# A change to a kernel

A Trainium2 kernel in raw Bass. Each change is traced through the code before it is run; then its result is given, and at the end why.

## The inputs

From the reference program:

~~~python
kernel_name = 'mk_xattn_ffn_d1_seqx_r2_35db0b'
~~~

The reference program's inputs, by name, type and shape:

~~~text
x: float32 [8, 1024, 512]
ctx_1024: float32 [8, 64, 512]
L0_xattn_ln_l_w: float32 [512]
L0_xattn_ln_l_b: float32 [512]
L0_xattn_ln_c_w: float32 [512]
L0_xattn_ln_c_b: float32 [512]
L0_xattn_Wq: float32 [512, 1024]
L0_xattn_Wkv: float32 [512, 2048]
L0_xattn_Wo: float32 [1024, 512]
L0_xattn_bo: float32 [512]
L0_ffn_clip_x: float32 [1]
L0_ffn_clip_down: float32 [1]
L0_ffn_w_gate: float32 [1408, 512]
L0_ffn_w_up: float32 [1408, 512]
L0_ffn_w_down: float32 [512, 1408]
~~~

## The kernel

This version passes the check below. Parts that the changes do not touch are left out, as marked.

~~~python
import numpy as np
import concourse.bass as bass
import concourse.mybir as mybir
from contextlib import ExitStack
fp32 = mybir.dt.float32
fp16 = mybir.dt.float16
bf16 = mybir.dt.bfloat16
i32 = mybir.dt.int32
ALU = mybir.AluOpType
ACT = mybir.ActivationFunctionType
AX = mybir.AxisListType
P = 128
NB, NTOK, D = 8, 1024, 512
SEQ, H, DH = 64, 16, 64
INNER = H * DH
FF = 1408
GT = 512
NG = NB * NTOK // GT
TT = GT // P
DC = D // P
IC = INNER // P
KT = 8
KS = SEQ // KT
FT = FF // P
NCTX = NB * SEQ
EPS = 1e-5
CLIP = 11.0
QMAX = 127.0
MAGIC = 1.5 * 2.0 ** 23
# ... lines 30 to 51 left out
def wait_apart(eng, sem, v, passed):
    if not isinstance(v, int):
        eng.wait_ge(sem, v)
        eng.sem_inc(passed)
    elif v > 0:
# ... lines 57 to 66 left out
def constants(nc, sems, keep, vecs):
    ln_l_w, ln_l_b, bo, clip_x, clip_down = vecs
    with ExitStack() as ctx:
# ... lines 70 to 95 left out
        def _(dve):
# ... lines 97 to 101 left out
            nc.vector.tensor_scalar(keep.head_cols[:], heads16[:, 0:H], 1.0 / PROB_GAIN, None, ALU.mult)
# ... lines 103 to 108 left out
            nc.vector.tensor_scalar(keep.clips[:], keep.clips[:], 1.0 / QMAX, None, ALU.mult)
        @block.scalar
        def _(act):
            act.wait_ge(loaded, 5 * 16)
            nc.scalar.activation(keep.clips[:], keep.clips[:], ACT.Exp, scale=-1.0).then_inc(sig, 1)
        @block.tensor
        def _(pe):
            pe.wait_ge(made, 5)
            nc.tensor.transpose(heads16[:, 0:H], keep.head_rows[:], keep.ident32[0:H, 0:H]).then_inc(gready, 1)
# ... lines 118 to 121 left out
def weights(nc, sems, keep, ctx_in, ln_c_w, ln_c_b, wq, wkv, wo, w_gate, w_up, kv_d, wq_d):
    with ExitStack() as ctx:
        sb = lambda n, s, d: ctx.enter_context(nc.sbuf_tensor(n, s, d))
# ... lines 125 to 143 left out
        qb = sb("q_bias", [P, IC], fp32)
        qbd = sb("q_bias_diag", [P, IC * H], fp32)
        sbr = sb("score_bias_rows", [H, NCTX], fp32)
        sel = sb("score_bias_sel", [P, NCTX], fp32)
        C, WK, WV, WQ, WO, K, V = range(7)
        sc = sb("operand_scales", [P, 7, 2], fp32)
# ... lines 150 to 157 left out
        misc = ctx.enter_context(nc.psum_tensor("misc", [P, 512], fp32))
# ... lines 159 to 161 left out
        scale_of = [sem(f"aw_scale{k}") for k in range(7)]
        hi = [sem(f"aw_hi{k}") for k in range(7)]
        lo = [sem(f"aw_lo{k}") for k in range(7)]
        biases, bias_rows, bias_all, rows_out = sem("aw_biases"), sem("aw_bias_rows"), sem("aw_bias_all"), sem("aw_rows_out")
        qb_ready = sem("aw_qb_ready")
        c_turned, c_kept, q_turned, q_kept = sem("aw_c_turned"), sem("aw_c_kept"), sem("aw_q_turned"), sem("aw_q_kept")
        kv_ready, kv_taken, kv_stored = sem("aw_kv_ready"), sem("aw_kv_taken"), sem("aw_kv_stored")
        rows_known, rows_scaled, quantised = sem("ffn_rows_known"), sem("ffn_rows_scaled"), sem("ffn_quantised")
        f_turned, f_kept, f_stored = sem("ffn_turned_ready"), sem("ffn_kept"), sem("ffn_stored")
        magic_set, c_centred, c_normed = sem("magic_set"), sem("aw_c_centred"), sem("aw_c_normed")
        kvT = w1[:, :, :, :].rearrange("p k c n -> p k (c n)").rearrange("p k (c n) -> p k c n", n=NCTX)
        kv16 = w16[:, :, :, :, :].rearrange("p k a c n -> p k (a c n)").rearrange("p k (b a c s) -> p k b a c s", b=NB, a=2, s=SEQ)
        srcs = [w_gate.rearrange("(t p) d -> p t d", p=P), w_up.rearrange("(t p) d -> p t d", p=P)]
        def piece_view(piece, buf):
# ... lines 176 to 181 stand in the diff
        def _(sp):
            def load_piece(piece):
                w, k0, nk = FFN_PIECES[piece]
                if piece >= 2:
                    sp.wait_ge(quantised, piece - 1)
                sp.dma_start(piece_view(piece, raw[:, piece % 2]), srcs[w][:, k0:k0 + nk]).then_inc(ld_f[piece % 2], 16)
            def store_ffn(w):
                sp.wait_ge(f_kept, FT * (w + 1))
                sp.dma_start(wq_d[w], turned[:]).then_inc(f_stored, 16)
            def store_kv(kind):
                sp.wait_ge(hi[K + kind], IC)
                sp.wait_ge(lo[K + kind], IC)
                sp.dma_start(kv_d[:, :, kind].rearrange("b p n -> p b n"),
                             kv16[:, kind].rearrange("p b a c s -> p b (a c s)")).then_inc(kv_stored, 16)
            sp.dma_start(cx[:], ctx_in.rearrange("b s d -> (b s) d").rearrange("(t p) d -> p t d", p=P)).then_inc(ld_c, 16)
            for k, v in enumerate((ln_c_w, ln_c_b)):
                sp.dma_start(cnorm[:, k], v.rearrange("(a n) -> a n", a=1).broadcast_to((P, D))).then_inc(ld_norm, 16)
            wk = wkv.rearrange("(c p) (k n) -> k p c n", p=P, k=2)
            sp.dma_start(w2[:], wq.rearrange("(c p) n -> p c n", p=P)).then_inc(ld_q, 16)
            sp.dma_start(w1[:, 0], wk[0]).then_inc(ld_k, 16)
            sp.dma_start(w1[:, 1], wk[1]).then_inc(ld_v, 16)
            load_piece(0)
            load_piece(1)
            sp.wait_ge(hi[WQ], DC)
            sp.wait_ge(lo[WQ], DC)
            sp.wait_ge(biases, 1)
            sp.dma_start(w2[:, :, :].rearrange("p c n -> p (c n)").rearrange("p (c n) -> p c n", c=IC),
                         wo.rearrange("(c p) n -> p c n", p=P)).then_inc(ld_o, 16)
            load_piece(2)
# ... lines 211 to 218 stand in the diff
        def _(pool):
            nc.gpsimd.memset(magic[:], MAGIC).then_inc(magic_set, 1)
            pool.wait_ge(ld_norm, 32)
            for t in range(TT):
                pool.wait_ge(c_centred, t + 1)
                nc.gpsimd.tensor_tensor(cx[:, t], cx[:, t], cnorm[:, 0], ALU.mult).then_inc(c_normed, 1)
                pool.wait_ge(c_normed, 2 * t + 1)
                nc.gpsimd.tensor_tensor(cx[:, t], cx[:, t], cnorm[:, 1], ALU.add).then_inc(c_normed, 1)
            def over_partitions(k):
                pool.wait_ge(all_max, k + 1)
                nc.gpsimd.partition_all_reduce(ag[:, k:k + 1], am[:, k:k + 1], P, bass.bass_isa.ReduceOp.max).then_inc(gathered, 1)
            for k in range(7):
                over_partitions(k)
        @block.vector
        def _(dve):
# ... lines 234 to 239 left out
            def operand_scale(k):
                n = order.index(k)
                scale, inv = sc[:, k, 0:1], sc[:, k, 1:2]
                dve.wait_ge(gathered, n + 1)
                do(nc.vector.tensor_scalar(inv, ag[:, n:n + 1], 2.0 ** -100, None, ALU.max))
                do(nc.vector.tensor_scalar(inv.bitcast(i32), inv.bitcast(i32), 0x7F800000, None, ALU.bitwise_and))
                do(nc.vector.reciprocal(scale, inv))
                nc.vector.tensor_scalar(inv, inv, 2.0 ** -OPER_TOP, None, ALU.mult).then_inc(scale_of[k], 1)
                nc.vector.tensor_scalar(scale, scale, 2.0 ** OPER_TOP, None, ALU.mult).then_inc(scale_of[k], 1)
                dve.wait_ge(scale_of[k], 2)
            def f_range(piece):
                w, k0, nk = FFN_PIECES[piece]
                scale, inv = keep.row_scale[:, w, k0:k0 + nk], row_inv[:, w, k0:k0 + nk]
                dve.wait_ge(ld_f[piece % 2], 16 * (piece // 2 + 1))
                do(nc.vector.tensor_reduce(scale, piece_view(piece, raw[:, piece % 2]), AX.X, ALU.max, apply_absolute_value=True))
                do(nc.vector.tensor_scalar(scale, scale, 1.0 / QMAX, None, ALU.mult))
                nc.vector.reciprocal(inv, scale).then_inc(rows_known, 1)
            def f_round(piece):
                n = FFN_PIECES[piece][2] * D
                dve.wait_ge(rows_scaled, tiles_before(piece + 1))
                if piece > 0:
                    dve.wait_ge(f_turned, tiles_before(piece))
                nc.vector.tensor_scalar(quant[:, 0:n], raw[:, piece % 2, 0:n], MAGIC, QMAX, ALU.subtract, ALU.min).then_inc(quantised, 1)
# ... lines 263 to 269 left out
            for t in range(TT):
                nc.vector.tensor_scalar(cx[:, t, :], cx[:, t, :], cmv[:, t, 0:1], cr[:, t:t + 1], ALU.subtract, ALU.mult).then_inc(c_centred, 1)
# ... lines 272 to 280 left out
            operand_scale(WK)
            operand_scale(C)
            do(nc.vector.tensor_tensor(kv_back[:, 0:1], sc[:, C, 1:2], sc[:, WK, 1:2], ALU.mult))
            operand_scale(WQ)
            nc.vector.tensor_scalar(wcol[:, 1], wcol[:, 0], sc[:, WQ, 0:1], None, ALU.mult).then_inc(scale_of[WQ], 1)
            dve.wait_ge(hi[C], 1)
            nc.vector.scalar_tensor_tensor(c16[:, 1], cx[:], sc[:, C, 0:1], c16[:, 0], ALU.mult, ALU.subtract).then_inc(lo[C], 1)
            def weight_low(kind):
                for c in range(DC):
                    dve.wait_ge(hi[WK + kind], c + 1)
                    nc.vector.scalar_tensor_tensor(w16[:, kind, 1, c], w1[:, kind, c], sc[:, WK + kind, 0:1], w16[:, kind, 0, c],
                                                   ALU.mult, ALU.subtract).then_inc(lo[WK + kind], 1)
# ... lines 293 to 296 left out
            operand_scale(WV)
            do(nc.vector.tensor_tensor(kv_back[:, 1:2], sc[:, C, 1:2], sc[:, WV, 1:2], ALU.mult))
            dve.wait_ge(scale_of[WQ], 3)
            for c in range(DC):
                dve.wait_ge(hi[WQ], c + 1)
                nc.vector.scalar_tensor_tensor(q16[:, 1, c], w2[:, c], wcol[:, 1, c:c + 1], q16[:, 0, c],
                                               ALU.mult, ALU.subtract).then_inc(lo[WQ], 1)
            weight_low(1)
            dve.wait_ge(biases, 1)
            do(nc.vector.memset(qbd[:], 0.0))
            do(nc.vector.tensor_scalar(qb[:], misc[:, 0:IC], DH ** -0.5, None, ALU.mult))
            nc.vector.tensor_copy(qbd[0:64, 0:IC * H:H + 2], qb[0:64, :]).then_inc(qb_ready, 1)
            nc.vector.tensor_copy(qbd[64:128, 1:IC * H:H + 2], qb[64:128, :]).then_inc(qb_ready, 1)
            f_round(0)
            f_range(1)
            def kv_range(kind):
                dve.wait_ge(kv_taken, IC * (kind + 1))
                amax_of(kvT[:, kind].rearrange("p c n -> p (c n)"), K + kind)
            def kv_low(kind):
                for c in range(IC):
                    dve.wait_ge(hi[K + kind], c + 1)
                    sv = kvT[:, kind, c, :].rearrange("p (b s) -> p b s", b=NB)
# ... lines 319 to 342 stand in the diff
                                       keep.own_row[:].rearrange("p (a s) -> p a s", a=1).broadcast_to((P, NCTX // KS, KS)),
                                       ALU.mult))
            nc.vector.tensor_reduce(keep.score_bias[:], sel[:].rearrange("p (n s) -> p n s", s=KS), AX.X, ALU.add)
            do(nc.vector.tensor_tensor(keep.score_scale[:], sc[:, WQ, 1:2], sc[:, K, 1:2], ALU.mult))
            do(nc.vector.tensor_scalar(keep.score_scale[:], keep.score_scale[:], 1.0 / (LN_GAIN * FOLD_GAIN), None, ALU.mult))
            do(nc.vector.tensor_tensor(keep.out_scale[:], sc[:, WO, 1:2], sc[:, V, 1:2], ALU.mult))
            do(nc.vector.tensor_scalar(keep.out_scale[:], keep.out_scale[:], 1.0 / (PROB_GAIN * FOLD_GAIN), None, ALU.mult))
            nc.vector.reciprocal(keep.out_unscale[:], keep.out_scale[:])
        @block.scalar
        def _(act):
            def f_scale(piece):
                w, k0, nk = FFN_PIECES[piece]
                act.wait_ge(rows_known, piece + 1)
                for k in range(nk):
                    at = piece_view(piece, raw[:, piece % 2])[:, k]
                    nc.scalar.activation(at, at, ACT.Identity, scale=row_inv[:, w, k0 + k:k0 + k + 1], bias=magic[:]).then_inc(rows_scaled, 1)
            def f_keep(first, last):
                for n in range(first, last):
                    act.wait_ge(f_turned, n + 1)
                    if n == FT:
                        act.wait_ge(f_stored, 16)
                    dst = turned[:, :].rearrange("p (c i) -> p c i", c=DC)[:, :, (n % FT) * P:(n % FT + 1) * P]
                    nc.scalar.activation(dst, tf[n % 2][:, 0:D].rearrange("p (c n) -> p c n", c=DC), ACT.Copy).then_inc(f_kept, 1)
            def weight_high(kind):
                act.wait_ge(scale_of[WK + kind], 2)
                for c in range(DC):
                    nc.scalar.activation(w16[:, kind, 0, c], w1[:, kind, c], ACT.Copy, scale=sc[:, WK + kind, 0:1]).then_inc(hi[WK + kind], 1)
            def take_kv(n):
                kind, c = n // IC, n % IC
# ... lines 372 to 374 left out
                nc.scalar.activation(kvT[:, kind, c, :], ps[n % 3][:], ACT.Copy, scale=kv_back[:, kind:kind + 1]).then_inc(kv_taken, 1)
            def kv_high(kind, chunks=range(IC)):
                act.wait_ge(scale_of[K + kind], 2)
                act.wait_ge(kv_ready, IC * (kind + 1))
                for c in chunks:
                    nc.scalar.activation(kv16[:, kind, :, 0, c, :], kvT[:, kind, c, :].rearrange("p (b s) -> p b s", b=NB),
                                         ACT.Copy, scale=sc[:, K + kind, 0:1]).then_inc(hi[K + kind], 1)
            act.wait_ge(scale_of[C], 2)
            nc.scalar.activation(c16[:, 0], cx[:], ACT.Copy, scale=sc[:, C, 0:1]).then_inc(hi[C], 1)
            weight_high(0)
            for u in range(2 * TT):
                act.wait_ge(c_turned, u + 1)
                nc.scalar.activation(cT[:, u // TT, :, (u % TT) * P:(u % TT + 1) * P],
                                     tp[u % 2][:, 0:D].rearrange("p (c n) -> p c n", c=DC), ACT.Copy).then_inc(c_kept, 1)
            act.wait_ge(magic_set, 1)
            def q_keep(u0):
                for u in range(u0, u0 + 2):
                    act.wait_ge(q_turned, u + 1)
                    nc.scalar.activation(keep.wqT16[:, u // IC, u % IC, :], tp[u % 2][:, 0:D], ACT.Copy).then_inc(q_kept, 1)
            act.wait_ge(scale_of[WQ], 3)
            for c in range(DC):
                nc.scalar.activation(q16[:, 0, c], w2[:, c], ACT.Copy, scale=wcol[:, 1, c:c + 1]).then_inc(hi[WQ], 1)
            take_kv(0)
            take_kv(1)
            weight_high(1)
            take_kv(2)
            f_scale(0)
            for n in range(3, 8):
                take_kv(n)
            f_scale(1)
# ... lines 405 to 421 stand in the diff
        @block.tensor
        def _(pe):
            def turn_ffn(first, last):
                for n in range(first, last):
                    piece = max(q for q in range(len(FFN_PIECES)) if tiles_before(q) <= n)
                    k = n - tiles_before(piece)
                    pe.wait_ge(quantised, piece + 1)
                    if n >= 2:
                        pe.wait_ge(f_kept, n - 1)
                    for c in range(DC):
                        ins = nc.tensor.transpose(tf[n % 2][:, c * P:(c + 1) * P], piece_view(piece, quant)[:, k, c * P:(c + 1) * P],
                                                  keep.ident_b[:])
                    ins.then_inc(f_turned, 1)
            def product(n):
                kind = n // IC
                if n % IC == 0:
                    pe.wait_ge(hi[WK + kind], DC)
                    pe.wait_ge(lo[WK + kind], DC)
                if n >= 3:
                    pe.wait_ge(kv_taken, n - 2)
                for c in range(DC):
                    w = slice((n % IC) * P, (n % IC + 1) * P)
# ... lines 444 to 447 left out
            for n in range(IC):
                for c in range(DC):
                    ins = nc.tensor.matmul(misc[:, n:n + 1], w2[:, c, n * P:(n + 1) * P], keep.cols[:, 1, c:c + 1],
                                           start=(c == 0), stop=(c == DC - 1))
            ins.then_inc(biases, 1)
            for u in range(2 * TT):
                pe.wait_ge((hi, lo)[u // TT][C], 1)
# ... lines 455 to 459 left out
            pe.wait_ge(c_kept, 2 * TT)
            def turn_q(u0):
                pe.wait_ge(lo[WQ], DC)
                pe.wait_ge(hi[WQ], DC)
                for u in range(u0, u0 + 2):
                    if u >= 2:
                        pe.wait_ge(q_kept, u - 1)
                    for c in range(DC):
                        w = slice((u % IC) * P, (u % IC + 1) * P)
                        ins = nc.tensor.transpose(tp[u % 2][:, c * P:(c + 1) * P], q16[:, u // IC, c, w], keep.ident_h[:])
                    ins.then_inc(q_turned, 1)
            for n in range(IC):
                product(n)
# ... lines 473 to 485 stand in the diff
            turn_ffn(FT + 6, 2 * FT)
def attention(nc, sems, keep, x_in, kv_d, fold_d, x1_d):
    with ExitStack() as ctx:
        sb = lambda n, s, d: ctx.enter_context(nc.sbuf_tensor(n, s, d))
        sem = sems
        x = sb("x", [P, 4, TT, D], fp32)
        E = sb("E", [P, KT, GT], fp32)
        p16 = sb("p16", [P, 2, 2, KT, GT], fp16)
        yT = sb("yT", [P, 2, 2, DC, GT], fp16)
        y = sb("y", [P, 2, D], fp32)
        y16 = sb("y16", [P, 2, TT, D], fp16)
        esum = sb("esum", [P, GT], fp32)
        rtok = sb("rtok", [P, TT, H], fp32)
        rexp = sb("rexp", [P, TT, H, KS], fp32)
# ... lines 500 to 502 left out
        kvb = sb("kvb", [P, 2, 2, IC, SEQ], fp16)
        bd = sb("bd", [P, 2, 2, IC, KT, 2, KS], fp16)
# ... lines 505 to 535 left out
        def wait(eng, s, v):
            if not isinstance(v, int) or v > 0:
                eng.wait_ge(s, v)
        def first(b):
            return isinstance(b, int) and b == 0
# ... lines 541 to 547 left out
        def _(sp):
# ... lines 549 to 555 left out
            def spill_fold(b, k):
                wait_apart(sp, v_lo, 8 * b + 2 * k + 2, passed)
                if k == 0:
                    wait_apart(sp, fold_loaded, 16 * IC * b, passed)
                sp.dma_start(fold_d[k].rearrange("a p q n -> p a q n"), stage[:, k]).then_inc(fold_spilled[k], 16)
            def load_fold(b):
                for k in range(4):
                    wait_apart(sp, fold_spilled[k], 16 * b + 16, passed)
                for q in range(IC):
# ... lines 565 to 599 left out
        def _(pool):
# ... lines 601 to 616 left out
            def add_up(g):
                for t in range(1, KT):
# ... lines 619 to 622 left out
                    elif t > 1:
# ... lines 624 to 646 left out
        def _(act):
            def keep_yT(g, j, t):
# ... lines 649 to 651 left out
                nc.scalar.activation(yT[:, j, :, :, t * P:(t + 1) * P],
                                     pt[:, :, :].rearrange("p a (c n) -> p a c n", c=DC), ACT.Copy).then_inc(yT_kept, 1)
            def fold_keys(b):
                for u in range(8):
                    act.wait_ge(m_psum, 8 * b + u + 1)
                    nc.scalar.activation(M2[:, 0, u // 2, :, u % 2, :], ring[u % 4][:].rearrange("p (t u) -> p t u", t=KT),
                                         ACT.Copy, scale=FOLD_GAIN).then_inc(m_hi, 1)
            def fold_values(b, q):
# ... lines 660 to 662 left out
                nc.scalar.activation(stage[:, q // 2, 0, q % 2], ring[q % 4][:], ACT.Copy, scale=FOLD_GAIN).then_inc(v_hi, 1)
            def exp(b, g, even, t):
# ... lines 665 to 669 left out
                nc.scalar.activation(E[:, t], ring[t % 4][:], ACT.Exp, scale=keep.score_scale[:], bias=sbias[:, t:t + 1]).then_inc(exps, 1)
            def high(g, j, t):
# ... lines 672 to 674 left out
                nc.scalar.activation(p16[:, j, 0, t], E[:, t], ACT.Copy).then_inc(prob_hi, 1)
            def rescale(g, slot):
                act.wait_ge(x_biased, g + 1)
                nc.scalar.activation(x[:, slot], x[:, slot], ACT.Copy, scale=keep.out_unscale[:]).then_inc(x_scaled, 1)
# ... lines 679 to 684 left out
            def batch(b, u, par, more):
                nc.scalar.activation(sbias[:], keep.score_bias[:, bass.ds(8 * b, 8)], ACT.Copy).then_inc(bias_moved, 1)
# ... lines 687 to 711 left out
        def _(dve):
# ... lines 713 to 731 left out
            def split_rows(g, slot, ts=range(TT)):
                for t in ts:
                    nc.vector.tensor_scalar(y[:, t % 2], x[:, slot, t], mv[:, t, 0:1], rs[:, t:t + 1], ALU.subtract, ALU.mult).then_inc(ln_y, 1)
# ... lines 735 to 739 left out
                    nc.vector.tensor_tensor(y16[:, 1, t], y[:, t % 2], y16[:, 0, t], ALU.subtract).then_inc(y_split, 1)
            def fold_keys(b):
                for u in range(8):
                    dve.wait_ge(m_hi, 8 * b + u + 1)
                    nc.vector.scalar_tensor_tensor(M2[:, 1, u // 2, :, u % 2, :], ring[u % 4][:].rearrange("p (t u) -> p t u", t=KT),
                                                   FOLD_GAIN, M2[:, 0, u // 2, :, u % 2, :], ALU.mult, ALU.subtract).then_inc(m_lo, 1)
            def fold_values(b, qs=range(8)):
                for q in qs:
                    dve.wait_ge(v_hi, 8 * b + q + 1)
                    nc.vector.scalar_tensor_tensor(stage[:, q // 2, 1, q % 2], ring[q % 4][:], FOLD_GAIN, stage[:, q // 2, 0, q % 2],
                                                   ALU.mult, ALU.subtract).then_inc(v_lo, 1)
# ... lines 751 to 753 left out
            def invert(g):
                dve.wait_ge(dens, g + 1)
                nc.vector.reciprocal(rtok[:].rearrange("p t h -> p (t h)"), pd[:, 0:TT * H]).then_inc(rdens, 1)
                dve.wait_ge(rdens, 2 * g + 1)
                nc.vector.tensor_copy(rexp[:], rtok[:].rearrange("p t (h a) -> p t h a", a=1).broadcast_to((P, TT, H, KS))).then_inc(rdens, 1)
# ... lines 759 to 763 left out
            def low(g, j, t):
                dve.wait_ge(prob_hi, 8 * g + t + 1)
                nc.vector.tensor_tensor(p16[:, j, 1, t], E[:, t], p16[:, j, 0, t], ALU.subtract).then_inc(prob_lo, 1)
# ... lines 767 to 859 left out
        def _(pe):
# ... lines 861 to 880 left out
            def denominators(g):
                pe.wait_ge(sums, 7 * g + 7)
                wait(pe, prob, 8 * g)
                for t in range(TT):
                    ins = nc.tensor.matmul(pd[:, t * H:(t + 1) * H], esum[:, t * P:(t + 1) * P], keep.head_cols[:], start=True, stop=True)
# ... lines 886 to 891 left out
            def fold_keys(b):
                pe.wait_ge(bd_ready, 8 * b + 4)
                for u in range(8):
# ... lines 895 to 900 left out
                    for q in range(4):
                        pair = 4 * half + q
                        w = slice(c * P, (c + 1) * P)
                        ins = split_products(nc, out[:, :, q, :], keep.wqT16[:, 0, pair, w], keep.wqT16[:, 1, pair, w],
                                             bdf[:, pair, :].rearrange("p (t s) -> p t s", t=KT),
                                             bdf[:, IC + pair, :].rearrange("p (t s) -> p t s", t=KT), True, True)
                    ins.then_inc(m_psum, 1)
            def fold_values(b, q):
# ... lines 909 to 914 left out
                split_products(nc, ring[q % 4][:], bdf[:, 2 * IC + q, :], bdf[:, 3 * IC + q, :],
                               keep.wo16[:, 0, q], keep.wo16[:, 1, q], True, True).then_inc(v_psum, 1)
            def output(g, j, b, t):
                if t == 0 and j == 0:
                    pe.wait_ge(fold_loaded, 16 * IC * (b + 1))
# ... lines 920 to 962 left out
def ffn(nc, sems, keep, wq_d, w_down, x1_d, h_d, out):
    with ExitStack() as ctx:
        sb = lambda n, s, d: ctx.enter_context(nc.sbuf_tensor(n, s, d))
        sem = sems
        w = sb("w", [P, 3, FT * D], bf16)
        gate_scale = sb("gate_scale", [P, FT], fp32)
        rowq = sb("rowq", [P, NG * TT], fp32)
        rtmp = sb("rtmp", [P, NG * TT], fp32)
        rvar = sb("rvar", [P, NG * TT], fp32)
        far = sb("far", [P, NG * TT], fp32)
        one = sb("one", [P, 8], fp32)
        hscale = sb("hscale", [P, FT], fp32)
        hmax = sb("hmax", [P, FT], fp32)
        hmax_g = sb("hmax_g", [P, FT], fp32)
        down = sb("down", [P, D], fp32)
# ... lines 978 to 983 stand in the diff
        xqT = sb("xqT", [P, 2, DC, GT], bf16)
        sg = sb("sg", [P, 4, GT], fp32)
# ... lines 986 to 992 stand in the diff
        wg = w[:, 0].rearrange("p (c i) -> p c i", c=DC)
        wu = w[:, 1].rearrange("p (c i) -> p c i", c=DC)
        wd = w[:, 2].rearrange("p (t n) -> p t n", t=FT)
        passed = sem("passed_f")
        w_loaded = [sem(f"w_loaded{k}") for k in range(3)]
        d_known, d_scaled, d_rounded, d_turned, d_kept, d_diag, d_spread = (
            sem("d_known"), sem("d_scaled"), sem("d_rounded"), sem("d_turned"), sem("d_kept"), sem("d_diag"), sem("d_spread"))
        step, range_in, range_all = sem("f_step"), sem("range_in"), sem("range_all")
        a_loaded = [sem("a_loaded0"), sem("a_loaded1")]
        x_step, x_rounded, x_turned, x_kept = sem("x_step"), sem("x_rounded"), sem("x_turned"), sem("x_kept")
        gates, ups, silus, hs, reaches, hmaxs = sem("gates"), sem("ups"), sem("silus"), sem("hs"), sem("reaches"), sem("hmaxs")
        h_stored = [sem("h_stored0"), sem("h_stored1")]
# ... lines 1005 to 1011 left out
        NPAIR = NG // 2
        PAIR = 2 * FT
        TURN_AT = (6, 7, 8, 9)
# ... lines 1015 to 1017 left out
        def wait(eng, s, v):
            if not isinstance(v, int) or v > 0:
                eng.wait_ge(s, v)
        def over_pairs(eng, pair):
            pair(0, True, (0, 1), True)
            with eng.Fori(1, NPAIR - 2) as b:
                pair(b, True, (0, 1), True)
            pair(NPAIR - 2, True, (2, 3), False)
            pair(NPAIR - 1, False, (0, 1), False)
        def over_quads(eng, quad):
            quad(0, True)
            with eng.Fori(1, NG // 4 - 1) as i:
                quad(i, True)
            quad(NG // 4 - 1, False)
# ... lines 1032 to 1040 stand in the diff
        @block.sync
        def _(sp):
            def load_a(g, j, b):
                wait_apart(sp, x_rounded, 2 * b - 1 + j, passed)
                sp.dma_start(xa[:, j], x1_d[g]).then_inc(a_loaded[j], 16)
            def load_h(i, k):
                wait_apart(sp, h_rounded, 2 * (4 * i + k - 3), passed)
                sp.dma_start(hb[:, (2 + k) % 4], h_d[group_at(i, k)]).then_inc(h_loaded[(2 + k) % 4], 16)
            def load_r(i, k):
                slot = (2 + k) % 4
                wait_apart(sp, out_stored[slot], 16 * i, passed)
                sp.dma_start(xa[:, slot], x1_d[group_at(i, k)]).then_inc(r_loaded[slot], 16)
            load_a(0, 0, 0)
# ... lines 1054 to 1056 left out
            sp.dma_start(draw, w_down.rearrange("(c p) i -> p c i", p=P)).then_inc(w_loaded[2], 16)
            def up_pair(b, more, slots, store):
                for j in range(2):
                    if more:
                        load_a(2 * b + 2 + j, j, b + 1)
                    if store:
                        wait_apart(sp, hs, FT * (2 * b + j + 1), passed)
                        sp.dma_start(h_d[2 * b + j], hb[:, slots[j]]).then_inc(h_stored[j], 16)
# ... lines 1065 to 1069 left out
            for j in range(2):
                sp.wait_ge(h_stored[j], 16 * (NPAIR - 2))
            def down_quad(i, more):
                for k in range(4):
                    if more:
                        load_h(i + 1, k)
                    wait_apart(sp, added, 4 * (4 * i + k) + 4, passed)
                    slot = (2 + k) % 4
                    sp.dma_start(og[group_at(i, k)], xa[:, slot]).then_inc(out_stored[slot], 16)
                    if k == 0:
                        load_r(i, 3)
                    elif more:
                        load_r(i + 1, k - 1)
            over_quads(sp, down_quad)
            for k in range(4):
                sp.wait_ge(out_stored[k], 16 * NG // 4)
        @block.gpsimd
# ... lines 1087 to 1095 stand in the diff
                    pool.wait_ge(r_loaded[slot], 16 * i + 16)
                    for t in range(TT):
                        pool.wait_ge(down_taken, 4 * q + t + 1)
                        nc.gpsimd.tensor_tensor(xa[:, slot, t], xa[:, slot, t], sg[:, t], ALU.add).then_inc(added, 1)
            over_quads(pool, down_quad)
        @block.scalar
        def _(act):
            def keep_x(g, j, t):
                act.wait_ge(x_turned, 4 * g + t + 1)
                if t == 0:
                    wait(act, ups, FT * (g - 1))
                nc.scalar.activation(xqT[:, j, :, t * P:(t + 1) * P], px[t % 2][:, 0:D].rearrange("p (c n) -> p c n", c=DC),
                                     ACT.Copy).then_inc(x_kept, 1)
            def silu(b, m):
                n = PAIR * b + m
                act.wait_ge(gates, n + 1)
                wait(act, hs, n - since(m, 4) + 1)
                nc.scalar.activation(sg[:, m % 4], pg[m % 2][:], ACT.Silu, scale=gate_scale[:, m % FT:m % FT + 1]).then_inc(silus, 1)
            act.wait_ge(scales_ready, 1)
            act.wait_ge(magic_set, 1)
            for t in range(TT):
                keep_x(0, 0, t)
            def up_pair(b, more, slots, store):
                for m in range(PAIR):
                    silu(b, m)
                    j, i = m // FT, m % FT
                    if i in TURN_AT and (j == 0 or more):
                        keep_x(2 * b + j + 1, 1 - j, TURN_AT.index(i))
                    if first_pair(b) and m in D_SCALE:
# ... lines 1125 to 1131 stand in the diff
            over_pairs(act, up_pair)
            act.wait_ge(down_scales, 1)
            def down_quad(i, more):
                for k in range(4):
                    slot = (2 + k) % 4
                    wait(act, h_loaded[slot], 16 * i)
                    for m in range(FT):
                        nc.scalar.activation(hb[:, slot, m], hb[:, slot, m], ACT.Identity, scale=hscale[:, m:m + 1], bias=magic[:]).then_inc(h_scaled, 1)
            over_quads(act, down_quad)
        @block.vector
        def _(dve):
            do = Counter(dve, step)
            rows = keep.rows
# ... lines 1145 to 1147 left out
            do(nc.vector.tensor_tensor(far[:], rows[:, :, 2], rows[:, :, 0], ALU.subtract))
            do(nc.vector.tensor_tensor(rtmp[:], rows[:, :, 0], rows[:, :, 3], ALU.subtract))
# ... lines 1150 to 1160 left out
            def round_x(g, j, b, parts):
                if 0 in parts:
                    dve.wait_ge(a_loaded[j], 16 * b + 16)
                    for t in range(TT):
                        k = 4 * g + t
                        col = slice(k, k + 1) if isinstance(k, int) else bass.ds(k, 1)
                        nc.vector.tensor_scalar(xa[:, j, t], xa[:, j, t], rows[:, col, 0], rowq[:, col], ALU.subtract, ALU.mult).then_inc(x_step, 1)
                if 1 in parts:
                    dve.wait_ge(x_step, 5 * g + 4)
                    nc.vector.tensor_scalar(xa[:, j], xa[:, j], QMAX, -QMAX - 1.0, ALU.min, ALU.max).then_inc(x_step, 1)
                if 2 in parts:
                    dve.wait_ge(x_step, 5 * g + 5)
                    wait(dve, x_turned, 4 * g)
                    nc.vector.tensor_scalar(xq[:], xa[:, j], MAGIC, MAGIC, ALU.add, ALU.subtract).then_inc(x_rounded, 1)
            def hidden(b, m, slots):
                n = PAIR * b + m
                dve.wait_ge(silus, n + 1)
                dve.wait_ge(ups, n + 1)
                nc.vector.tensor_tensor(hb[:, slots[m // FT], m % FT], pu[m % 4][:], sg[:, m % 4], ALU.mult).then_inc(hs, 1)
            def reach(b, m, slots):
                dve.wait_ge(hs, PAIR * b + m + 1)
                i = m % FT
                nc.vector.tensor_reduce(hmax_g[:, i:i + 1], hb[:, slots[m // FT], i], AX.X, ALU.max, apply_absolute_value=True).then_inc(reaches, 1)
            round_x(0, 0, 0, range(3))
            def down_range(c):
                dve.wait_ge(w_loaded[2], 16)
                do(nc.vector.tensor_reduce(drow[:, 0, c:c + 1], draw[:, c], AX.X, ALU.max, apply_absolute_value=True))
# ... lines 1188 to 1196 stand in the diff
                    if slots[j] < 2:
                        wait(dve, h_stored[j], 16 * b if store else 16 * (b - 1))
                    for i in range(FT):
                        hidden(b, FT * j + i, slots)
                        if i > 0:
                            reach(b, FT * j + i - 1, slots)
                        if i in (2, 3, 4) and (j == 0 or more):
                            round_x(g + 1, 1 - j, b + j, (i - 2,))
# ... lines 1205 to 1212 stand in the diff
            over_pairs(dve, up_pair)
            dve.wait_ge(hmaxs, NG)
            do(nc.vector.tensor_tensor(hmax[:], hmax[:], hscale[:], ALU.mult))
            nc.vector.tensor_reduce(one[:, 1:2], hmax[:], AX.X, ALU.max).then_inc(range_in, 1)
            dve.wait_ge(range_all, 2)
            do(nc.vector.tensor_tensor(one[:, 6:7], one[:, 5:6], keep.clips[:, 1:2], ALU.mult))
            do(nc.vector.reciprocal(one[:, 7:8], one[:, 6:7]))
            nc.vector.tensor_scalar(hscale[:], hscale[:], one[:, 7:8], None, ALU.mult).then_inc(down_scales, 1)
            dve.wait_ge(d_spread, 1)
            do(nc.vector.tensor_scalar(down[:], pg[0][:], one[:, 6:7], None, ALU.mult))
            def round_h(i, k):
                q, slot = 4 * i + k, (2 + k) % 4
                for n, (m0, m1) in enumerate(HALVES):
                    dve.wait_ge(h_scaled, FT * q + m1)
                    wait(dve, downs, 4 * (q - 1))
                    nc.vector.tensor_scalar(hq[:, k % 2, m0:m1], hb[:, slot, m0:m1], MAGIC, QMAX, ALU.subtract, ALU.min).then_inc(h_step, 1)
                    dve.wait_ge(h_step, 2 * q + n + 1)
                    nc.vector.tensor_scalar(hq[:, k % 2, m0:m1], hq[:, k % 2, m0:m1], -QMAX - 1.0, None, ALU.max).then_inc(h_rounded, 1)
# ... lines 1231 to 1235 left out
            def down_quad(i, more):
                for k in range(4):
                    if k < 3:
                        round_h(i, k + 1)
                    elif more:
# ... lines 1241 to 1245 left out
        def _(pe):
            def turn(g, t):
                if t == 0:
                    pe.wait_ge(x_rounded, g + 1)
                wait(pe, x_kept, 4 * g + t - 1)
# ... lines 1251 to 1253 left out
            def up(b, m):
                n = PAIR * b + m
                j, i = m // FT, m % FT
                if i == 0:
                    pe.wait_ge(x_kept, 4 * (2 * b + j) + 4)
                at = slice(i * P, (i + 1) * P)
                wait(pe, silus, n - 1)
                if m == 0 and isinstance(b, int) and b == 0:
                    pe.wait_ge(w_loaded[0], 16)
                    pe.wait_ge(w_loaded[1], 16)
                for c in range(DC):
                    ins = nc.tensor.matmul(pg[m % 2][:], wg[:, c, at], xqT[:, j, c], start=(c == 0), stop=(c == DC - 1))
                ins.then_inc(gates, 1)
                wait(pe, hs, n - since(m, 4) + 1)
                for c in range(DC):
                    ins = nc.tensor.matmul(pu[m % 4][:], wu[:, c, at], xqT[:, j, c], start=(c == 0), stop=(c == DC - 1))
                ins.then_inc(ups, 1)
            for t in range(TT):
                turn(0, t)
            def up_pair(b, more, slots, store):
                for m in range(PAIR):
# ... lines 1275 to 1288 stand in the diff
                                ins = nc.tensor.transpose(px[u % 2][:, c * P:(c + 1) * P], dq[:, c, u * P:(u + 1) * P], keep.ident_b[:])
                            ins.then_inc(d_turned, 1)
            over_pairs(pe, up_pair)
            pe.wait_ge(silus, NG * FT)
            pe.wait_ge(d_diag, DC)
            for c in range(DC):
                ins = nc.tensor.matmul(pg[0][:, c * P:(c + 1) * P], ones[:], diag[:, c], start=True, stop=True)
            ins.then_inc(d_spread, 1)
            pe.wait_ge(d_kept, FT)
            def down_tile(q, j, t):
                wait(pe, down_taken, 4 * (q - 1) + t + 1)
                for m in range(FT):
                    if t == 0 and m in (0, HALVES[1][0]):
# ... lines 1302 to 1309 left out
def program(nc, x, ctx_in, ln_l_w, ln_l_b, ln_c_w, ln_c_b, wq, wkv, wo, bo, clip_x, clip_down, w_gate, w_up, w_down, out):
    with ExitStack() as ctx:
        sb = lambda n, s, d: ctx.enter_context(nc.sbuf_tensor(n, s, d))
        keep = Kept()
        keep.ident32 = sb("ident32", [P, P], fp32)
        keep.ident_h = sb("ident_h", [P, P], fp16)
        keep.ident_b = sb("ident_b", [P, P], bf16)
        keep.head_cols = sb("head_cols", [P, H], fp32)
        keep.head_rows = sb("head_rows", [H, P], fp32)
        keep.own_row = sb("own_row", [P, KS], fp32)
        keep.cols = sb("norm_cols", [P, 2, DC], fp32)
        keep.bo = sb("bo", [P, D], fp32)
        keep.clips = sb("clips", [P, 2], fp32)
        keep.row_scale = sb("row_scale", [P, 2, FT], fp32)
        keep.score_bias = sb("score_bias", [P, NCTX // KS], fp32)
        keep.score_scale = sb("score_scale", [P, 1], fp32)
        keep.out_scale = sb("out_scale", [P, 1], fp32)
        keep.out_unscale = sb("out_unscale", [P, 1], fp32)
        keep.rows = sb("x1_rows", [P, NG * TT, 4], fp32)
        wq_d = nc.dram_tensor("ffn_weights", [2, P, FT * D], bf16).ap()
        kv_d = nc.dram_tensor("kv_parts", [NB, P, 2, 2 * IC * SEQ], fp16).ap()
# ... lines 1331 to 1337 left out
        with ExitStack() as fold:
            keep.wqT16 = fold.enter_context(nc.sbuf_tensor("wqT16", [P, 2, IC, D], fp16))
            keep.wo16 = fold.enter_context(nc.sbuf_tensor("wo16", [P, 2, IC, D], fp16))
# ... lines 1341 to 1365 left out
~~~

## The check

Each version is built for the chip and then run in the instruction-level simulator with its race detector on. The run must end, and the outputs must be finite and agree with the reference within bounds. A version can fail by a data race, a semaphore race, a deadlock, NaN or inf, wrong values, a read of memory that it has not written, or a refusal by the build. The simulator fills memory that was never written with NaN and refuses most reads of bytes that still belong to an earlier tile.

## Change 1, to the kernel above

~~~diff
--- before.py
+++ after.py
@@ -176,6 +176,7 @@
             return buf[:, 0:FFN_PIECES[piece][2] * D].rearrange("p (t d) -> p t d", d=D)
         def wo32(c):
             return w2[:, c].rearrange("p (k n) -> p k n", k=2)
+        F_TURN = ((0, 2), (2, 4), (4, 6), (6, 6), (6, 8), (8, 10), (10, 11), (11, 11))
         tiles_before = lambda piece: sum(nk for _, _, nk in FFN_PIECES[:piece])
         block = ctx.enter_context(nc.Block())
         @block.sync
@@ -211,8 +212,8 @@
             load_piece(3)
             store_ffn(0)
             store_kv(0)
+            store_kv(1)
             store_ffn(1)
-            store_kv(1)
             sp.wait_ge(f_stored, 32)
             sp.wait_ge(kv_stored, 32)
         @block.gpsimd
@@ -319,24 +320,24 @@
                     nc.vector.scalar_tensor_tensor(kv16[:, kind, :, 1, c, :], sv, sc[:, K + kind, 0:1], kv16[:, kind, :, 0, c, :],
                                                    ALU.mult, ALU.subtract).then_inc(lo[K + kind], 1)
             kv_range(0)
-            f_round(1)
             operand_scale(K)
             f_range(2)
+            f_round(1)
             kv_low(0)
             dve.wait_ge(ld_o, 16)
             amax_of(w2[:, :, :].rearrange("p c n -> p (c n)"), WO)
+            operand_scale(WO)
             f_round(2)
             f_range(3)
-            operand_scale(WO)
-            dve.wait_ge(bias_rows, 1)
-            nc.vector.tensor_copy(sbr[:], misc[0:H, :]).then_inc(rows_out, 1)
             for c in range(DC):
                 dve.wait_ge(hi[WO], c + 1)
                 nc.vector.scalar_tensor_tensor(keep.wo16[:, 1, 2 * c:2 * c + 2], wo32(c), sc[:, WO, 0:1],
                                                keep.wo16[:, 0, 2 * c:2 * c + 2], ALU.mult, ALU.subtract)
             kv_range(1)
+            dve.wait_ge(bias_rows, 1)
+            nc.vector.tensor_copy(sbr[:], misc[0:H, :]).then_inc(rows_out, 1)
+            operand_scale(V)
             f_round(3)
-            operand_scale(V)
             kv_low(1)
             dve.wait_ge(bias_all, 1)
             do(nc.vector.tensor_tensor(sel[:].rearrange("p (n s) -> p n s", s=KS), misc[:].rearrange("p (n s) -> p n s", s=KS),
@@ -405,17 +406,18 @@
             for n in range(IC):
                 take_kv(IC + n)
                 q_keep(2 * n)
-                f_keep(2 * n, min(2 * n + 2, FT))
+                f_keep(*F_TURN[n])
                 if n == 1:
                     kv_high(0, range(4))
                 elif n == 2:
                     kv_high(0, range(4, 8))
-                elif n == 4:
+                elif n == 3:
                     f_scale(2)
+                elif n == 5:
+                    act.wait_ge(scale_of[WO], 2)
+                    for c in range(DC):
+                        nc.scalar.activation(keep.wo16[:, 0, 2 * c:2 * c + 2], wo32(c), ACT.Copy, scale=sc[:, WO, 0:1]).then_inc(hi[WO], 1)
             f_scale(3)
-            act.wait_ge(scale_of[WO], 2)
-            for c in range(DC):
-                nc.scalar.activation(keep.wo16[:, 0, 2 * c:2 * c + 2], wo32(c), ACT.Copy, scale=sc[:, WO, 0:1]).then_inc(hi[WO], 1)
             f_keep(FT, FT + 6)
             kv_high(1)
             f_keep(FT + 6, 2 * FT)
@@ -473,13 +475,11 @@
             for n in range(IC):
                 product(IC + n)
                 turn_q(2 * n)
-                turn_ffn(2 * n, min(2 * n + 2, FT))
-                if n == 1:
-                    pe.wait_ge(qb_ready, 2)
-                    pe.wait_ge(kv_taken, IC)
-                    for c in range(IC):
-                        ins = nc.tensor.matmul(misc[0:H, :], qbd[:, c * H:(c + 1) * H], kvT[:, 0, c, :], start=(c == 0), stop=(c == IC - 1))
-                    ins.then_inc(bias_rows, 1)
+                turn_ffn(*F_TURN[n])
+            pe.wait_ge(qb_ready, 2)
+            for c in range(IC):
+                ins = nc.tensor.matmul(misc[0:H, :], qbd[:, c * H:(c + 1) * H], kvT[:, 0, c, :], start=(c == 0), stop=(c == IC - 1))
+            ins.then_inc(bias_rows, 1)
             turn_ffn(FT, FT + 6)
             pe.wait_ge(rows_out, 1)
             nc.tensor.matmul(misc[:], keep.head_rows[:], sbr[:], start=True, stop=True).then_inc(bias_all, 1)
@@ -978,6 +978,7 @@
         magic = sb("magic_f", [P, 1], fp32)
         ones = sb("ones", [P, P], fp32)
         diag = sb("scale_diag", [P, DC, P], fp32)
+        dq = sb("down_quant", [P, DC, FF], bf16)
         drow = sb("down_rows", [P, 2, DC], fp32)
         xa = sb("xa", [P, 4, TT, D], fp32)
         xq = sb("xq", [P, TT, D], bf16)
@@ -986,7 +987,6 @@
         hb = sb("hb", [P, 4, FT, GT], fp32)
         hq = w[:, 0:2].rearrange("p j (i n) -> p j i n", n=GT)
         draw = hb[:, 2].rearrange("p i n -> p (i n)").rearrange("p (c i) -> p c i", c=DC)
-        dq = hb[:, 3].rearrange("p i n -> p (i n)").bitcast(bf16)[:, 0:DC * FF].rearrange("p (c i) -> p c i", c=DC)
         pg = [ctx.enter_context(nc.psum_tensor(f"pg{i}", [P, 512], fp32)) for i in range(2)]
         pu = [ctx.enter_context(nc.psum_tensor(f"pu{i}", [P, 512], fp32)) for i in range(4)]
         px = [ctx.enter_context(nc.psum_tensor(f"px{i}", [P, 1024], bf16)) for i in range(2)]
@@ -1032,9 +1032,11 @@
         def group_at(i, k):
             return 4 * i + k - 4 if not isinstance(i, int) or i > 0 else NG - 4 + k
         HALVES = ((0, 6), (6, FT))
-        D_RANGE, D_SCALE, D_ROUND, D_TURN = (5, 6, 7, 8), (6, 7, 8, 9), (8, 9, 10, 11), (12, 13, 14, 15, 16)
+        D_RANGE, D_SCALE, D_TURN = (6, 9, 12, 19), (7, 10, 13, 20), (12, 13, 14, 15, 16)
         def first_pair(b):
             return isinstance(b, int) and b == 0
+        def turning_pair(b):
+            return isinstance(b, int) and b == NPAIR - 2
         def d_units(m):
             u = 2 * D_TURN.index(m)
             return range(u, FT if m == D_TURN[-1] else u + 2)
@@ -1087,9 +1089,16 @@
         def _(pool):
             nc.gpsimd.memset(magic[:], MAGIC).then_inc(magic_set, 1)
             nc.gpsimd.memset(ones[:], 1.0).then_inc(magic_set, 1)
-            for k in range(2):
+            def over_partitions(k):
                 pool.wait_ge(range_in, k + 1)
                 nc.gpsimd.partition_all_reduce(one[:, 4 + k:5 + k], one[:, k:k + 1], P, bass.bass_isa.ReduceOp.max).then_inc(range_all, 1)
+            def down_round(c):
+                pool.wait_ge(d_scaled, c + 1)
+                nc.gpsimd.tensor_scalar(dq[:, c], draw[:, c], MAGIC, QMAX, ALU.subtract, ALU.min).then_inc(d_rounded, 1)
+            over_partitions(0)
+            for c in range(DC):
+                down_round(c)
+            over_partitions(1)
             def down_quad(i, more):
                 for k in range(4):
                     q, slot = 4 * i + k, (2 + k) % 4
@@ -1125,7 +1134,7 @@
                         c = D_SCALE.index(m)
                         act.wait_ge(d_known, c + 1)
                         nc.scalar.activation(draw[:, c], draw[:, c], ACT.Identity, scale=drow[:, 1, c:c + 1], bias=magic[:]).then_inc(d_scaled, 1)
-                    if first_pair(b) and m in D_TURN:
+                    if turning_pair(b) and m in D_TURN:
                         for u in d_units(m):
                             act.wait_ge(d_turned, u + 1)
                             nc.scalar.activation(wd[:, u], px[u % 2][:, 0:D], ACT.Copy).then_inc(d_kept, 1)
@@ -1188,9 +1197,6 @@
                 do(nc.vector.tensor_scalar(drow[:, 0, c:c + 1], drow[:, 0, c:c + 1], 1.0 / QMAX, None, ALU.mult))
                 nc.vector.reciprocal(drow[:, 1, c:c + 1], drow[:, 0, c:c + 1]).then_inc(d_known, 1)
                 nc.vector.tensor_scalar(diag[:, c], keep.ident32[:], drow[:, 0, c:c + 1], None, ALU.mult).then_inc(d_diag, 1)
-            def down_round(c):
-                dve.wait_ge(d_scaled, c + 1)
-                nc.vector.tensor_scalar(dq[:, c], draw[:, c], MAGIC, QMAX, ALU.subtract, ALU.min).then_inc(d_rounded, 1)
             def up_pair(b, more, slots, store):
                 for j in range(2):
                     g = 2 * b + j
@@ -1205,8 +1211,6 @@
                         m = FT * j + i
                         if first_pair(b) and m in D_RANGE:
                             down_range(D_RANGE.index(m))
-                        if first_pair(b) and m in D_ROUND:
-                            down_round(D_ROUND.index(m))
                     reach(b, FT * j + FT - 1, slots)
                     dve.wait_ge(reaches, FT * (g + 1))
                     nc.vector.tensor_tensor(hmax[:], hmax[:], hmax_g[:], ALU.max).then_inc(hmaxs, 1)
@@ -1275,14 +1279,14 @@
                     up(b, m)
                     j, i = m // FT, m % FT
                     if i in TURN_AT and (j == 0 or more):
-                        if first_pair(b) and m == FT + TURN_AT[0]:
+                        if turning_pair(b) and m == FT + TURN_AT[0]:
                             pe.wait_ge(d_kept, FT)
                         turn(2 * b + j + 1, TURN_AT.index(i))
-                    if first_pair(b) and m in D_TURN:
+                    if turning_pair(b) and m in D_TURN:
                         pe.wait_ge(d_rounded, DC)
                         for u in d_units(m):
                             if u < 2:
-                                pe.wait_ge(x_kept, 2 * TT)
+                                pe.wait_ge(x_kept, 8 * b + 8)
                             else:
                                 pe.wait_ge(d_kept, u - 1)
                             for c in range(DC):
~~~

### Trace

1. The hunks, in order.
   - weights: `F_TURN` is added.
   - SP: `store_kv(1)` moves ahead of `store_ffn(1)`.
   - DVE: `f_range(2)` and `f_round(1)` swap. `operand_scale(WO)`, `operand_scale(V)` and the `sbr` copy move.
   - ACT: `f_keep(*F_TURN[n])`, `f_scale(2)` at n=3, the high part of `keep.wo16` at n=5.
   - PE: `turn_ffn(*F_TURN[n])`. The `misc[0:H]` product moves after the loop and loses its `kv_taken` wait.
   - ffn buffers: `dq` becomes its own SBUF tensor and no longer aliases `hb[:, 3]`.
   - ffn constants: `D_RANGE` and `D_SCALE` change, `D_ROUND` goes, `turning_pair` is added.
   - Pool: gains `down_round`, between the two partition reductions.
   - ACT and PE: the down-weight transposes move to pair NPAIR-2. DVE loses `down_round`.

2. `F_TURN` covers 0-2, 2-4, 4-6, nothing, 6-8, 8-10, 10-11, nothing: all 11 tiles once, the same on PE and ACT. `FFN_PIECES` is left out; a 6/5 split matches the `FT + 6` boundaries. Does PE at n=4 block on `quantised` 2? `f_round(1)` needs `f_turned` 6, given at n=2, and `rows_scaled` 11 from `f_scale(1)`, before the ACT loop. `f_range(2)` ahead of it needs `load_piece(2)`, which waits for `quantised` 1, given by `f_round(0)`. No cycle appears.

3. Does ACT at n=5 block on `scale_of[WO]`? DVE gets there after `kv_low(0)` (needs `hi[K]` 8, issued by ACT at n=1 and n=2), `ld_o`, and the gather. `f_round(2)` follows the scale and needs `f_turned` 11, which PE reaches at n=6 once ACT leaves n=5. The order of range submissions stays K, WO, V, so `gathered` indices still match. The wait is satisfiable.

4. The bias product drops `pe.wait_ge(kv_taken, IC)`. `product(15)` already waited for `kv_taken` 14, above 8, so `kvT[:, 0]` is complete. DVE waits for `bias_rows` after `kv_range(1)`, and PE signals it before `turn_ffn(FT, ...)`. `rows_out` comes before `f_round(3)`. PE wants only `quantised` 3 before it waits for `rows_out`, and `f_round(2)` gives that earlier. `kv_high(1)` on ACT comes after tile 16, available without `f_round(3)`. On SP, `store_kv(1)` before `store_ffn(1)` blocks nobody, because ACT waits only for `f_stored` 16, from `store_ffn(0)`. These waits close too.

5. SBUF growth in ffn is 4 x 1408 x 2 = 11264 bytes. The large tensors are hb 90112, w 33792, xa 32768, xqT 8192, sg 8192, xq 4096, diag 2048, down 2048, ones 512 and about 1300 of small ones. With dq that is about 194300, and the kept tensors add about 5100, giving about 199400. The Trainium skill's SBUF page puts the usable size near 208 KiB, or 212992. `wqT16` and `wo16` must already be released by then, since the version before would otherwise be at about 220900. The printed tensors fit. The Pool `tensor_scalar` works from SBUF to SBUF, which is legal for that engine.

6. First pair: DVE `down_range` at m = 6, 9, 12, 19 and ACT at m = 7, 10, 13, 20. ACT at m=7 waits for `d_known` 1, which DVE gives after `hidden(0, 6)`; that needs `silus` 7, already issued. The last, m=20, needs `d_known` 4 from m=19. Pool takes `d_scaled` 1 to 4 and raises `d_rounded` to 4. `over_partitions(0)` comes first and still serves the first range request. `range_in` 2 comes only after the pairs, so its place last is harmless.

7. Transposes in pair b=6 (NPAIR = 8). `turning_pair(6)` holds, as `over_pairs` passes an int. `x_kept` must reach 8*6+8 = 56, which is groups 0 to 13; group 13 is turned at m = 6 to 9. `d_kept` 11 is awaited at m = 17, and ACT makes its copies at m = 12 to 16. `px` is ordered by these waits.

8. Who now reads `draw`, and who overwrites it? `draw = hb[:, 2]...`, with 4 x 1408 = 5632 elements, equal to 11 x 512, so it fills the whole slot. Pool reads it in `nc.gpsimd.tensor_scalar(dq[:, c], draw[:, c], ...)`. `pair(NPAIR - 2, True, (2, 3), False)` makes DVE write it: `hidden(6, 0)` writes `hb[:, 2, 0]`, which holds `draw[:, 0]` columns 0 to 511. Before the change the reader was DVE as well; now two engines share the slot.

9. Does any wait carry Pool's completion to DVE before `hidden(6, 0)`? At pair 6 the line `if slots[j] < 2` skips the `h_stored` wait. `hidden` waits for `silus` and `ups`, both 133. The semaphores Pool raises are `magic_set`, `range_all`, `d_rounded` and, much later, `added`. DVE waits for `range_all` 2 only after all pairs; `range_all` 1 comes before `down_round`. DVE has no wait on `d_rounded`.

10. Could the ordering come through another engine? The only printed wait for `d_rounded` is PE's, under `turning_pair(b) and m in D_TURN`, first at m = 12, after `up(6, 12)`. The gates and ups that DVE needs for m = 0 to 10 were issued by PE before that wait. ACT waits for `d_turned` at m = 12 as well. The whole slot 2 is written at m = 0 to 10, with nothing behind `d_rounded`. Pairs 1 to 5 hold no such wait. ACT's own access to `draw` is ordered through `silus`, but Pool's read comes later than `d_scaled` and is not covered. The DVE pair body and the Pool block up to that point are entirely printed.

11. Likely timing puts Pool's reads near pairs 0 and 1, long before pair 6, so values would probably be right and no hang is foreseen. The Trainium skill's overview says engines are parallel and order only through semaphores, so distance in time is no ordering. The fault is structural on every schedule: Pool's reads of `draw` against DVE's writes to `hb[:, 2]` in pair 6. The reservation is whether the detector reports accesses far apart in time. The weights part and the moved transposes close. The forecast is a data race on `hb[:, 2]`.

Verdict before the run: it fails with a data race (chance of passing: 14 in 100).

### Result

The version failed with a data race.

~~~text
RaceCondition: Single-core race (core 0)
WRITE(hb) without proper synchronization with prior op READ(hb) which is Pool instruction #220, but this WRITE is only synchronized with Pool instructions through #218.
Prior Instruction I-7927 :  PL TensorScalarPtr wait:S[d_scaled]>=1 out=[dt.bfloat16@down_quant_set:[[5632, 128], [1, 1408]]] in=[dt.float32@hb_set+11264:[[22528, 128], [1, 1408]], 12582912, 127] op0=AluOpType.subtract reverse0=False op1=AluOpType.min reverse1=False apply_transpose=False is_tensor_scalar_addr=False is_scalar_tensor_tensor=False is_tensor_tensor_scan=False negate_second_output=False  update:S[d_rounded]++1
Current Instruction I-9227 : DVE TensorTensor wait:S[ups]>=133 out=[dt.float32@hb_set+11264:[[22528, 128], [1, 512]]] in=[dt.float32@pu0_set:[[512, 128], [1, 512]], dt.float32@sg_set:[[2048, 128], [1, 512]]] op=AluOpType.mult  update:S[hs]++1
~~~

## Trying a fix

Steps 8 and 9 found this fault. The read at hb+11264, raising `d_rounded`, is Pool's `down_round(0)`, instruction #220; the DVE write behind `ups` 133 is `hidden(6, 0)`. DVE needs a wait for all DC rounds before slot 2 is reused.

~~~diff
--- before.py
+++ after.py
@@ -1201,4 +1201,6 @@
                 for j in range(2):
                     g = 2 * b + j
+                    if turning_pair(b) and j == 0:
+                        dve.wait_ge(d_rounded, DC)
                     if slots[j] < 2:
                         wait(dve, h_stored[j], 16 * b if store else 16 * (b - 1))
~~~

With `d_rounded` at 4, all four Pool reads of `draw` precede every DVE write to `hb[:, 2]`. Pool needs only `range_in` 1 and `d_scaled` 4, both raised by the end of pair 0, so no cycle arises. No buffer or count changes. The remaining risk is a second fault in the moved transposes or the down phase, whose printed waits close. Chance of passing: 90 in 100.

The patched version passed the check.

The run confirms the added wait and shows no second fault; the patched version was not run on a chip. The patch cures the race. It holds all of pair 6's DVE writes until all four rounds are done, though `hidden(6, 0)` touches only `draw[:, 0]`. That `range_in` 1 is "raised by the end of pair 0" rests on left-out lines. The transposes' move passed, but no run tested it alone.

## Why change 1 failed

The deciding rule, from the Trainium skill's overview, is that engines run in parallel and only semaphores order them. Before the change DVE did the reading itself, and PE's `pe.wait_ge(d_rounded, DC)` stood in the first pair, ahead of all later `ups`. On a chip nothing orders the pair, yet the read becomes ready in pair 0 and the write comes in pair 6, so corruption looks unlikely (not run).

The trace in hindsight. The forecast was right, for the right cause. Steps 8 to 10 decided it. One number in step 4 is false: "`product(15)` already waited for `kv_taken` 14". The line `pe.wait_ge(kv_taken, n - 2)` gives 13, still above 8, so the removed wait stays covered. Step 3's "once ACT leaves n=5" asks for more than the printed waits do: PE's n=6 needs from ACT's n=5 only the `q_keep` and `f_keep` that stand before the wait for `scale_of[WO]`. Step 2 rested on the unprinted `FFN_PIECES`. The result settles step 11's doubt whether the detector reports accesses far apart in time: here it did. The patched version keeps the other moves and passed, so the doubts of steps 2 to 7 about deadlock and space are settled for the check.

To carry over. When a read of a buffer moves to another engine, find every later write to the same storage, under any alias, and for each writer on another engine trace a chain of semaphore waits from the new reader to it, directly or through other engines; a writer on the new reader's own engine often needs a wait or an explicit drain too. When a wait moves to a later loop trip, check which accesses it used to precede.
